# A change to a kernel

A Trainium2 kernel in Tile. Each change is traced through the code before it is run; then its result is given, and at the end why.

## The inputs

From the reference program:

~~~python
kernel_name = 'mk_conv_preact_d4_conv_nhwc96_2ac7f2'
~~~

The reference program's inputs, by name, type and shape:

~~~text
x: float32 [8, 64, 64, 96]
L0_conv_in_proj_w: float32 [384, 96]
L0_conv_conv_w: float32 [192, 1, 3, 3]
L0_conv_conv_b: float32 [192]
L0_conv_x_proj_weight: float32 [4, 38, 192]
L0_conv_dt_projs_weight: float32 [4, 192, 6]
L0_conv_dt_projs_bias: float32 [4, 192]
L0_conv_A_logs: float32 [768, 16]
L0_conv_Ds: float32 [768]
L0_conv_ln_gamma: float32 [192]
L0_conv_ln_beta: float32 [192]
L0_conv_out_proj_w: float32 [96, 192]
L1_conv_in_proj_w: float32 [384, 96]
L1_conv_conv_w: float32 [192, 1, 3, 3]
L1_conv_conv_b: float32 [192]
L1_conv_x_proj_w: float32 [4, 38, 192]
L1_conv_A_logs: float32 [4, 6]
L1_conv_Ds: float32 [4, 6, 32]
L1_conv_dt_bias: float32 [4, 6]
L1_conv_ln_w: float32 [192]
L1_conv_ln_b: float32 [192]
L1_conv_out_proj_w: float32 [96, 192]
L2_conv_in_proj_w: float32 [384, 96]
L2_conv_conv_w: float32 [192, 1, 3, 3]
L2_conv_conv_b: float32 [192]
L2_conv_x_proj_weight: float32 [4, 38, 192]
L2_conv_dt_projs_weight: float32 [4, 192, 6]
L2_conv_dt_projs_bias: float32 [4, 192]
L2_conv_A_logs: float32 [768, 16]
L2_conv_Ds: float32 [768]
L2_conv_out_norm_w: float32 [192]
L2_conv_out_norm_b: float32 [192]
L2_conv_out_proj_w: float32 [96, 192]
L3_conv_W1: float32 [384, 96]
L3_conv_b1: float32 [384]
L3_conv_W2: float32 [96, 384]
L3_conv_b2: float32 [96]
L3_conv_coef: float32 [384, 3]
~~~

## The kernel

This version passes the check below. Parts that the changes do not touch are left out, as marked.

~~~python
from contextlib import ExitStack
import numpy as np
import concourse.bass as bass
import concourse.tile as tile
from concourse import mybir
from concourse._compat import with_exitstack
F32 = mybir.dt.float32
AF = mybir.ActivationFunctionType
ALU = mybir.AluOpType
PSUM = bass.MemoryType.PSUM
DRAM = bass.MemoryType.DRAM
H = W = 64
L = H * W
DM = 96
NST = 16
RK = 6
XR = RK + 2 * NST
K = 4
LC = 512
NCH = L // LC
NCG = 6
NSG = 4
Q = 128
NQ = L // Q
HID = 384
C_IN = 0
C_XP = C_IN + 384
C_OUT = C_XP + K * 2 * XR
C_CW = C_OUT + 192
C_CB = C_CW + 18
C_D = C_CB + 2
C_G = C_D + 8
# ... lines 33 to 38 stand in the diff
K_TF = K_ID + 128
K_TB = K_TF + 128
K_UF = K_TB + 128
K_UB = K_UF + 128
# ... lines 43 to 49 stand in the diff
    tc: tile.TileContext,
    x: bass.AP,
    w0: bass.AP,
    dt0: bass.AP,
    dx0: bass.AP,
    a0: bass.AP,
    w1: bass.AP,
# ... lines 57 to 63 left out
    b3: bass.AP,
    consts: bass.AP,
    out: bass.AP,
):
    nc = tc.nc
    batch = x.shape[0]
    wp = ctx.enter_context(tc.tile_pool(name="weights", bufs=1))
    def resident(name, src, shape):
        t = wp.tile(shape, F32, name=name)
        nc.sync.dma_start(t, src)
        return t
    cst = resident("cst", consts, [128, K_ALL])
    w0s = resident("w0s", w0, [DM, C_ALL])
    a0s = resident("a0s", a0, [128, K * 24])
    w1s = resident("w1s", w1, [DM, C_ALL])
    r1s = resident("r1s", r1.partition_broadcast(128), [128, 48])
    w2s = resident("w2s", w2, [DM, C_ALL])
# ... lines 81 to 87 stand in the diff
    tris = (cst[:, K_TF : K_TF + 128], cst[:, K_TB : K_TB + 128])
    past = (cst[:, K_UF : K_UF + 128], cst[:, K_UB : K_UB + 128])
# ... lines 90 to 99 stand in the diff
        nc.scalar.activation(a, a, AF.Exp)
        nc.vector.tensor_scalar_mul(a, a, -1.0)
    def skip_sum(name, w):
        d = wp.tile([DM, 2], F32, name=name)
        nc.vector.tensor_add(d, w[:, C_D : C_D + 2], w[:, C_D + 2 : C_D + 4])
        nc.vector.tensor_add(d, d, w[:, C_D + 4 : C_D + 6])
        nc.vector.tensor_add(d, d, w[:, C_D + 6 : C_D + 8])
# ... lines 107 to 110 left out
    coef = w3bs[:, 3 * DM + 3 : 3 * DM + 12].rearrange("p (m j) -> p m j", m=3)
    lin = wp.tile([128, 3], F32, name="lin")
    nc.vector.tensor_mul(lin, coef[:, :, 2], b1)
    nc.vector.tensor_add(lin, lin, coef[:, :, 1])
    b2 = wp.tile([128, DM], F32, name="b2")
    with (
        tc.tile_pool(name="setup", bufs=2) as sp,
        tc.tile_pool(name="setup_ps", bufs=1, space=PSUM) as pp,
    ):
        wdts = []
        for i, (dtw, dtx) in enumerate(((dt0, dx0), (dt2, dx2))):
            left = sp.tile([RK, K * 192], F32, name="left")
            nc.sync.dma_start(left, dtx)
            right = sp.tile([RK, K * 192], F32, name="right")
            nc.sync.dma_start(right, dtw)
            wdt = wp.tile([DM, K, 2, 192], F32, name=f"wdt{i}")
            for k in range(K):
                pw = pp.tile([DM, 2, 192], F32, name="pw", bufs=2)
                for hf in range(2):
                    nc.tensor.matmul(
                        pw[:, hf, :],
                        left[:, k * 192 + hf * 96 : k * 192 + hf * 96 + 96],
                        right[:, k * 192 : k * 192 + 192],
                        start=True,
                        stop=True,
# ... lines 136 to 145 stand in the diff
    def group_norm(sp, pp, xs, tag):
        stats = sp.tile([DM, 8, 6], F32, name="stats")
        for j in range(8):
            nc.vector.bn_stats(stats[:, j, :], xs[:, j * 512 : (j + 1) * 512])
        mv = sp.tile([DM, 2], F32, name="mv")
        nc.vector.bn_aggr(mv, stats)
        pm = pp.tile([DM, 512], F32, name="pm", tag=tag)
        nc.tensor.matmul(pm[:, 0:1], group, mv[:, 0:1], start=True, stop=True)
        sb = sp.tile([DM, 2], F32, name="sb")
        dev = sp.tile([DM, 1], F32, name="dev")
# ... lines 156 to 159 left out
        pv = pp.tile([DM, 512], F32, name="pv", tag=tag)
        nc.tensor.matmul(pv[:, 0:1], group, dev, start=True, stop=True)
        nc.scalar.activation(dev, pv[:, 0:1], AF.Sqrt, bias=eps[:DM])
        nc.vector.reciprocal(sb[:, 0:1], dev)
        nc.vector.scalar_tensor_tensor(
            sb[:, 1:2], sb[:, 1:2], -1.0, sb[:, 0:1], ALU.mult, ALU.mult
        )
        return sb
    def load(pool, xd):
        xs = pool.tile([DM, L], F32, name="xs", bufs=1)
        for j in range(4):
            s = slice(j * 1024, (j + 1) * 1024)
            nc.sync.dma_start(xs[:, s], xd[:, s])
        return xs
    def front(sp, xd, w, u):
        with (
            tc.tile_pool(name="front", bufs=2) as fp,
            tc.tile_pool(name="front_ps", bufs=4, space=PSUM) as pp,
        ):
            xs = load(fp, xd)
            sb = group_norm(sp, pp, xs, "pf")
# ... lines 181 to 186 left out
            for j in range(8):
                xn = fp.tile([DM, 512], F32, name="xn")
                nc.gpsimd.tensor_scalar(
                    xn, xs[:, j * 512 : (j + 1) * 512], sb[:, 0:1], sb[:, 1:2], ALU.mult, ALU.add
# ... lines 191 to 213 left out
    def back(xd, w, sb, y):
        with (
            tc.tile_pool(name="back", bufs=2) as bp,
            tc.tile_pool(name="back_ps", bufs=2, space=PSUM) as pp,
        ):
            xs = load(bp, xd)
            for j in range(8):
# ... lines 221 to 228 left out
                pv = pp.tile([DM, 512], F32, name="pv")
# ... lines 230 to 271 left out
        nc.scalar.activation(v_abs, v_abs, AF.Exp, scale=-1.0)
# ... lines 273 to 277 left out
    def view(t, wh, at, n):
        if not wh:
            return t[:, at : at + n]
        return t.rearrange("p (h w) -> p w h", w=64)[:, at // 64 : (at + n) // 64, :]
    def cut(t, wh):
        return t.rearrange("p (w h) -> p w h", h=64) if wh else t
    def selective_scan(w, wdt, a, u, y):
        xproj = w[:, C_XP : C_XP + K * 2 * XR].rearrange("p (k j r) -> p k j r", k=K, j=2)
# ... lines 286 to 293 left out
        with (
            tc.tile_pool(name="dram", bufs=2, space=DRAM) as dp,
            tc.tile_pool(name="chunk", bufs=2) as cp,
            tc.tile_pool(name="soft", bufs=1) as tp,
            tc.tile_pool(name="scan", bufs=3) as gp,
            tc.tile_pool(name="state", bufs=2) as stp,
            tc.tile_pool(name="p_misc", bufs=1, space=PSUM) as pmp,
            tc.tile_pool(name="p_du", bufs=1, space=PSUM) as pup,
            tc.tile_pool(name="p_da", bufs=3, space=PSUM) as pap,
            tc.tile_pool(name="p_y", bufs=1, space=PSUM) as pyp,
            tc.manual_schedule(),
        ):
            made = {}
            def prepare(i):
                k, c = steps[i]
                wh, at = k % 2 == 1, c * LC
                uv = [view(u[:, hf, :], wh, at, LC) for hf in range(2)]
                m = made[i] = {}
                pb = pmp.tile([128, 2, LC], F32, name="pb", tag="misc")
                for hf in range(2):
                    nc.tensor.matmul(
                        pb[:32, 0, :],
                        xproj[:, k, hf, RK:XR],
                        uv[hf],
# ... lines 318 to 320 left out
                yield
                bcs = tp.tile([32, LC], F32, name="bcs")
                nc.scalar.copy(bcs, pb[:32, 0, :])
                bcd = dp.tile([32, LC], F32, name="bcd")
                nc.sync.dma_start(bcd, bcs)
                pv = pmp.tile([128, 2, LC], F32, name="pv", tag="misc")
                pv = pv[:DM]
                delta = tp.tile([DM, 2, LC], F32, name="delta")
                av = tp.tile([DM, 2, LC], F32, name="av")
                for hf in range(2):
                    for hi in range(2):
                        nc.tensor.matmul(
                            pv[:, hf, :],
                            wdt[:, k, hi, hf * 96 : hf * 96 + 96],
                            uv[hi],
# ... lines 336 to 338 left out
                    yield
                    bias = w[:, C_DTB + 2 * k + hf : C_DTB + 2 * k + hf + 1]
                    nc.scalar.activation(av[:, hf, :], pv[:, hf, :], AF.Abs, bias=bias)
                    nc.scalar.activation(delta[:, hf, :], pv[:, hf, :], AF.Relu, bias=bias)
                m["bc"] = bc = cp.tile([128, 2 * NSG, LC], F32, name="bc")
                src = bcd.rearrange("(j n) l -> n j l", n=4)
                for n in range(4):
                    nc.sync.dma_start(
                        bc[32 * n : 32 * n + 32],
                        src[n : n + 1].to_broadcast([32, 2 * NSG, LC]),
# ... lines 349 to 355 stand in the diff
                nc.scalar.activation(pv, pv, AF.Ln)
                yield
                nc.vector.tensor_sub(pv, pv, av)
                nc.vector.tensor_add(delta, delta, pv)
                dd = dp.tile([192, LC], F32, name="dd")
                m["dx"] = []
                for hf in range(2):
                    nc.sync.dma_start(dd[hf * 96 : hf * 96 + 96], delta[:, hf, :])
                    dx = cp.tile([128, 3, LC], F32, name="dx", bufs=3)
                    src = dd[hf * 96 : hf * 96 + 96].rearrange("(q c) l -> c q l", c=32)
                    for n in range(4):
                        nc.sync.dma_start(dx[32 * n : 32 * n + 32], src)
                    m["dx"].append(dx)
                m["du"] = du = tp.tile([DM, 2, LC], F32, name="du")
                for hf in range(2):
                    nc.gpsimd.tensor_mul(
                        cut(du[:, hf, :], wh), cut(delta[:, hf, :], wh), uv[hf]
# ... lines 373 to 381 stand in the diff
                for q in range(2):
                    rows = slice(32 * q, 32 * q + 32)
                    nc.tensor.matmul(
                        pu[:, q, :], sel[rows, :], m["du"][rows, hf, :], start=True, stop=True
                    )
            def decays(t):
                m, (k, _) = made[t // units], steps[t // units]
                hf, g = t % units // NSG, t % NSG
                m["da", t] = []
                for q in range(3):
                    da = pap.tile([128, LC], F32, name="da")
                    at = 3 * hf + q
                    nc.scalar.activation(
                        da, m["dx"][hf][:, q, :], AF.Exp, scale=av4[:, k, at, g : g + 1]
                    )
                    m["da", t].append(da)
            def with_b(t):
                m, g = made[t // units], t % NSG
                db = gp.tile([128, 2, LC], F32, name="db", bufs=2)
                nc.vector.tensor_mul(
                    db, m["pu"], m["bc"][:, g : g + 1, :].to_broadcast([128, 2, LC])
                )
                m["db", t] = db
# ... lines 405 to 411 stand in the diff
                hc = m.pop(("hc", t))
                if g == 0:
                    sums.append((pyp.tile([DM, LC], F32, name="py"), hf, steps[t // units]))
                for q in range(3):
                    nc.tensor.matmul(
                        sums[-1][0][32 * q : 32 * q + 32, :],
# ... lines 418 to 422 left out
            def add_y():
                py, hf, (k, c) = sums.pop(0)
                yv = view(y[:, hf, :], k % 2 == 1, c * LC, LC)
                nc.vector.tensor_add(yv, yv, cut(py, k % 2 == 1))
            parts = {}
            for i in range(len(steps)):
                for n in range(8):
                    parts.setdefault(units * (i - 1) - 3 + n, []).append(i)
            going = {}
            def prepare_parts(t):
                for i in parts.get(t, ()):
                    if i not in going:
                        going[i] = prepare(i)
                    next(going[i], None)
# ... lines 437 to 439 left out
            decays(0)
# ... lines 441 to 443 left out
            state = None
            sums = []
            for t in range(total):
# ... lines 447 to 452 left out
                last = 0 if rev else LC - 1
                way = slice(None, None, -1) if rev else slice(None)
                if j == 0:
                    before, state = state, stp.tile([128, 3 * units], F32, name="state")
                if t + 1 < total:
                    decays(t + 1)
# ... lines 459 to 461 left out
                h = gp.tile([128, 3, LC], F32, name="h", bufs=2)
                das, db, db2 = m.pop(("da", t)), m.pop(("db", t)), m.pop(("db2", t))
                for q in range(3):
                    at = 3 * j + q
                    init = 0.0 if first else before[:, at : at + 1]
                    nc.vector.tensor_tensor_scan(
                        h[:, q, way],
                        das[q][:, way],
                        db2[:, way] if q == 2 else db[:, q, way],
                        init,
                        ALU.mult,
                        ALU.add,
                    )
                nc.scalar.copy(state[:, 3 * j : 3 * j + 3], h[:, :, last])
                if t > NSG and g == 1:
                    add_y()
                hc = gp.tile([128, 3, LC], F32, name="hc", bufs=2)
                nc.gpsimd.tensor_mul(
                    hc, h, m["bc"][:, NSG + g : NSG + g + 1, :].to_broadcast([128, 3, LC])
# ... lines 481 to 483 left out
                if t > 0:
                    total_y(t - 1)
                m["hc", t] = hc
                prepare_parts(t)
            total_y(total - 1)
            add_y()
# ... lines 490 to 513 stand in the diff
                            uv = [u[:, hf, c * Q : (c + 1) * Q] for hf in range(2)]
                        else:
                            uc = cp.tile([DM, 2, Q], F32, name="uc")
                            for hf in range(2):
                                nc.gpsimd.tensor_copy(
                                    cut(uc[:, hf, :], True), view(u[:, hf, :], True, c * Q, Q)
                                )
                            uv = [uc[:, hf, :] for hf in range(2)]
                        pt = ptp.tile([128, 192], F32, name="pt")
                        for hf in range(2):
                            nc.tensor.transpose(
                                pt[:, hf * 96 : hf * 96 + 96], uv[hf], ident[:DM, :DM]
# ... lines 526 to 542 stand in the diff
                        nc.vector.tensor_add(
                            t1[:, :, i, :],
                            xd[:, :, i, 0:RK],
                            bias.unsqueeze(1).to_broadcast([128, NQ, RK]),
                        )
                    nc.scalar.activation(dt, t1, AF.Relu)
                    nc.scalar.activation(t1, t1, AF.Abs)
                    softplus(t1, dt, t2)
# ... lines 551 to 667 stand in the diff
            sb = front(lp, xd, w, u)
            y = lp.tile([DM, 2, L], F32, name="y")
            for hf in range(2):
                nc.gpsimd.tensor_scalar_mul(y[:, hf, :], u[:, hf, :], d[:, hf : hf + 1])
            scan(u, y)
            back(xd, w, sb, y)
    def spectral_layer(xd, dst):
        with tc.tile_pool(name="spec", bufs=1) as lp, tc.tile_pool(name="spec2", bufs=2) as sp:
            xs = load(lp, xd)
            xn = lp.tile([DM, L], F32, name="xn")
            xt = lp.tile([64, 64, DM], F32, name="xt", tag="turn")
            x1 = lp.tile([64, 128, DM], F32, name="x1")
            g = lp.tile([128, 128, DM], F32, name="g")
            with tc.tile_pool(name="ps0", bufs=4, space=PSUM) as pp:
                sb = group_norm(lp, pp, xs, "t")
                for j in range(8):
                    s = slice(j * 512, (j + 1) * 512)
                    nc.gpsimd.tensor_scalar(
                        xn[:, s], xs[:, s], sb[:, 0:1], sb[:, 1:2], ALU.mult, ALU.add
                    )
                for h0 in range(0, 64, 4):
                    pt = pp.tile([64, 4, DM], F32, name="pt", tag="t")
                    for i in range(4):
                        nc.tensor.transpose(
                            pt[:, i, :], xn[:, (h0 + i) * 64 : (h0 + i) * 64 + 64], ident[:DM, :DM]
                        )
                    nc.vector.tensor_copy(xt[:, h0 : h0 + 4, :], pt)
                for c0 in range(0, DM, 4):
                    pt = pp.tile([64, 4, 128], F32, name="pt", tag="t")
                    for i in range(4):
                        nc.tensor.matmul(pt[:, i, :], xt[:, :, c0 + i], up, start=True, stop=True)
                    dv = x1[:, :, c0 : c0 + 4].rearrange("p w c -> p c w")
                    if c0 % 8:
                        nc.scalar.copy(dv, pt)
                    else:
                        nc.vector.tensor_copy(dv, pt)
            with (
                tc.tile_pool(name="ps1", bufs=2, space=PSUM) as pp,
                tc.tile_pool(name="ps3", bufs=3, space=PSUM) as ph,
            ):
                for w0_ in range(0, 128, 4):
# ... lines 709 to 711 left out
                    x2 = sp.tile([DM, 4 * 128], F32, name="x2")
                    nc.scalar.copy(x2, p2.rearrange("p a b -> p (a b)"))
                    f = sp.tile([128, 3, 4 * 128], F32, name="f")
                    for m in range(3):
# ... lines 716 to 719 left out
                        nc.scalar.activation(
# ... lines 721 to 723 left out
                            scale=coef[:, m, 2:3],
                            bias=lin[:, m : m + 1],
# ... lines 726 to 742 left out
            with tc.tile_pool(name="ps2", bufs=3, space=PSUM) as pp:
# ... lines 744 to 753 left out
                for h0 in range(0, 64, 4):
# ... lines 755 to 757 left out
                    for i in range(4):
                        nc.tensor.transpose(
                            p7[:, i, :], xs[:, (h0 + i) * 64 : (h0 + i) * 64 + 64], ident[:DM, :DM]
                        )
                    res = sp.tile([64, 4, DM], F32, name="res")
                    nc.scalar.copy(res, p7)
                    nc.vector.tensor_add(res, res, p6)
                    nc.sync.dma_start(dst[:, h0 : h0 + 4, :], res)
    with tc.For_i(0, batch, 1) as b:
        xd = xp.tile([DM, L], F32, name="xd")
        with (
            tc.tile_pool(name="load", bufs=1) as lp,
            tc.tile_pool(name="load_ps", bufs=2, space=PSUM) as pp,
        ):
# ... lines 772 to 777 left out
            for j in range(8):
                pt = pp.tile([DM, 4, 128], F32, name="pt")
                for i in range(4):
                    nc.tensor.transpose(pt[:, i, :], tok[:, 4 * j + i, :], ident)
                xs = lp.tile([DM, 512], F32, name="xs", bufs=2)
                nc.vector.tensor_copy(xs, pt.rearrange("p a b -> p (a b)"))
                nc.sync.dma_start(xd[:, j * 512 : (j + 1) * 512], xs)
        mamba_layer(xd, w0s, dsum[0], lambda u, y: selective_scan(w0s, wdts[0], a0s, u, y))
        mamba_layer(xd, w1s, dsum[1], lambda u, y: chunked_scan(w1s, u, y))
        mamba_layer(xd, w2s, dsum[2], lambda u, y: selective_scan(w2s, wdts[1], a2s, u, y))
        dst = out[bass.ds(b, 1)].rearrange("b h w c -> (b h) w c").rearrange("h w c -> w h c")
        spectral_layer(xd, dst)
def _constants():
    c = np.zeros((128, K_ALL), np.float64)
    m = np.arange(128)
    r, s = m[:, None], m[None, :]
    c[:DM, K_SEL : K_SEL + 128] = r[:DM] % 32 == s % 32
    c[:, K_RED : K_RED + 32] = r % 32 == s[:, :32]
    c[:, K_ID : K_ID + 128] = r == s
    c[:, K_TF : K_TF + 128] = r <= s
# ... lines 798 to 803 stand in the diff
    keep_dn = np.where(f < 32, 1.0, np.where(f == 32, 0.5, 0.0))
    wave = np.cos(2 * np.pi * (m[:, None, None] * (m[None, :, None] - m[None, None, :]) % 128) / 128)
    low_up = np.einsum("k,kij->ij", keep_up, wave) / 128
    low_dn = np.einsum("k,kij->ij", keep_dn, wave) / 128
    c[:64, K_UP : K_UP + 128] = 2 * low_up[:, ::2].T
    c[:, K_DN : K_DN + 64] = low_dn[::2, :].T
    return c.astype(np.float32)
def _halves(v):
    v = np.asarray(v)
    lead = v.shape[:-1]
    v = v.reshape(*lead, 2, DM)
    return np.moveaxis(v, -1, 0).reshape(DM, -1)
def _pack(in_proj, conv_w, conv_b, x_proj, ds, gamma, beta, out_proj, dt_bias=None):
    xproj = np.asarray(x_proj).reshape(K, XR, 2, DM).transpose(3, 0, 2, 1).reshape(DM, -1)
    conv = np.asarray(conv_w).reshape(2, DM, 9).transpose(1, 0, 2).reshape(DM, -1)
    parts = [
        np.asarray(in_proj).T,
        xproj,
        np.asarray(out_proj).reshape(DM, 2, DM).transpose(2, 1, 0).reshape(DM, -1),
        conv,
        _halves(conv_b),
        _halves(np.asarray(ds).reshape(K, 192)),
        _halves(gamma),
        _halves(beta),
        np.zeros((DM, 8), np.float32) if dt_bias is None else _halves(dt_bias),
    ]
    return np.ascontiguousarray(np.concatenate(parts, axis=1))
def _arrays(inputs):
    i = {k: np.asarray(v) for k, v in inputs.items()}
    def selective(p, gamma, beta):
# ... lines 834 to 844 left out
        dtw = np.ascontiguousarray(i[p + "dt_projs_weight"].transpose(2, 0, 1).reshape(RK, K * 192))
        dtx = np.ascontiguousarray(
            i[p + "x_proj_weight"][:, :RK].transpose(1, 0, 2).reshape(RK, K * 192)
# ... lines 848 to 890 left out
def kernel(**inputs):
# ... lines 892 to 895 left out
    for name, a in _arrays(inputs).items():
        a = np.ascontiguousarray(a)
        arrays[f"in_{name}_dram"] = a
        args.append(
            nc.dram_tensor(
# ... lines 901 to 904 left out
    args.append(nc.dram_tensor("out_0_dram", shape, F32, kind="ExternalOutput").ap())
# ... lines 906 to 909 left out
~~~

## The check

Each version is built for the chip and then run in the instruction-level simulator with its race detector on. The run must end, and the outputs must be finite and agree with the reference within bounds. A version can fail by a data race, a semaphore race, a deadlock, NaN or inf, wrong values, a read of memory that it has not written, or a refusal by the build. The simulator fills memory that was never written with NaN and refuses most reads of bytes that still belong to an earlier tile. Tile gives a tile its slot at its first write; tiles of one tag take their slots in the order in which the code first writes them, while other ready work may be reordered; a deadlock over slots is found when the kernel is built.

## Change 1, to the kernel above

~~~diff
--- before.py
+++ after.py
@@ -33,6 +33,7 @@
 C_B = C_G + 2
 C_DTB = C_B + 2
 C_ALL = C_DTB + 8
+LWC = 6 * RK + 2
 K_SEL = 0
 K_RED = K_SEL + 128
 K_ID = K_RED + 32
@@ -43,7 +44,11 @@
 K_GRP = K_UB + 128
 K_UP = K_GRP + 96
 K_DN = K_UP + 128
-K_ALL = K_DN + 64
+K_LW = K_DN + 64
+K_DIA = K_LW + 2 * LWC
+K_S6 = K_DIA + 6
+K_BLK = K_S6 + 4 * 96
+K_ALL = K_BLK + 192
 @with_exitstack
 def tile_vision_stack(
     ctx: ExitStack,
@@ -81,7 +86,6 @@
     a2s = resident("a2s", a2, [128, K * 24])
     w3as = resident("w3as", w3a, [DM, HID])
     w3bs = resident("w3bs", w3b, [128, 3 * DM + 12])
-    b3s = resident("b3s", b3.partition_broadcast(128), [128, DM])
     sel = cst[:DM, K_SEL:K_RED]
     red = cst[:, K_RED:K_ID]
     ident = cst[:, K_ID : K_ID + 128]
@@ -90,10 +94,14 @@
     group = cst[:DM, K_GRP : K_GRP + 96]
     up = cst[:64, K_UP : K_UP + 128]
     down = cst[:, K_DN : K_DN + 64]
+    lw_fixed = cst[:, K_LW : K_LW + 2 * LWC].rearrange("p (i r) -> p i r", i=2)
+    heads = cst[:, K_DIA : K_DIA + RK]
+    sel6 = cst[:, K_S6 : K_S6 + 4 * 96].rearrange("p (j m) -> p j m", j=4)
+    block = cst[:DM, K_BLK : K_BLK + 192]
     eps = wp.tile([128, 1], F32, name="eps")
     nc.vector.memset(eps, 1e-5)
-    ones = wp.tile([128, 128], F32, name="ones")
-    nc.vector.memset(ones, 1.0)
+    one = wp.tile([128, 1], F32, name="one")
+    nc.vector.memset(one, 1.0)
     avg = wp.tile([DM, DM], F32, name="avg")
     nc.vector.memset(avg, 1.0 / 192)
     for a in (a0s, a2s, r1s[:, 24:48]):
@@ -136,10 +144,12 @@
                     )
                 nc.vector.tensor_copy(wdt[:, k, :, :], pw)
             wdts.append(wdt)
+        b3s = sp.tile([128, DM], F32, name="b3s")
+        nc.sync.dma_start(b3s, b3.partition_broadcast(128))
         pb = pp.tile([128, DM], F32, name="pb")
         for m in range(3):
             c0 = sp.tile([128, 128], F32, name="c0")
-            nc.vector.tensor_scalar_mul(c0, ones, coef[:, m, 0:1])
+            nc.vector.tensor_copy(c0, coef[:, m, 0:1].to_broadcast([128, 128]))
             nc.tensor.matmul(pb, c0, w2t[:, m, :], start=(m == 0), stop=(m == 2))
         nc.vector.tensor_add(b2, pb, b3s)
     xp = ctx.enter_context(tc.tile_pool(name="residual", bufs=1, space=DRAM))
@@ -349,7 +359,7 @@
                     )
                 yield
                 nc.scalar.activation(av, av, AF.Exp, scale=-1.0)
-                nc.scalar.activation(pv, av, AF.Identity, bias=ones[:DM, 0:1])
+                nc.scalar.activation(pv, av, AF.Identity, bias=one[:DM])
                 yield
                 nc.vector.scalar_tensor_tensor(av, pv, -1.0, av, ALU.add, ALU.subtract)
                 yield
@@ -373,9 +383,10 @@
                     )
                 dud = dp.tile([32, 2, LC], F32, name="dud")
                 nc.sync.dma_start(dud, du[64:96])
-                m["du2"] = du2 = cp.tile([128, 2, LC], F32, name="du2")
-                for n in range(4):
-                    nc.sync.dma_start(du2[32 * n : 32 * n + 32], dud)
+                m["du2"] = [cp.tile([128, LC], F32, name="du2", bufs=3) for _ in range(2)]
+                for hf in range(2):
+                    for n in range(4):
+                        nc.sync.dma_start(m["du2"][hf][32 * n : 32 * n + 32], dud[:, hf, :])
             def spread(t):
                 m, hf = made[t // units], t % units // NSG
                 m["pu"] = pu = pup.tile([128, 2, LC], F32, name="pu")
@@ -405,7 +416,7 @@
             def with_b2(t):
                 m, hf, g = made[t // units], t % units // NSG, t % NSG
                 db = gp.tile([128, LC], F32, name="db2")
-                nc.gpsimd.tensor_mul(db, m["du2"][:, hf, :], m["bc"][:, g, :])
+                nc.gpsimd.tensor_mul(db, m["du2"][hf], m["bc"][:, g, :])
                 m["db2", t] = db
             def total_y(t):
                 m, hf, g = made[t // units], t % units // NSG, t % NSG
@@ -490,24 +501,29 @@
     def chunked_scan(w, u, y):
         xproj = w[:, C_XP : C_XP + K * 2 * XR].rearrange("p (k j r) -> p k j r", k=K, j=2)
         for o in range(2):
-            with (
-                tc.tile_pool(name="order", bufs=1) as op,
-                tc.tile_pool(name="chunk1", bufs=2) as cp,
-                tc.tile_pool(name="state1", bufs=3) as stp,
-            ):
+            with tc.tile_pool(name="order", bufs=1) as op:
                 xt = op.tile([128, NQ, 192], F32, name="xt")
-                xd = op.tile([128, NQ, 2, XR], F32, name="xd")
+                xd = op.tile([128, NQ, 2, RK + NST], F32, name="xd")
                 dt = op.tile([128, NQ, 2, RK], F32, name="dt")
-                dt_a = op.tile([128, NQ, 2, RK], F32, name="dt_a")
-                e_cum = op.tile([128, NQ, 2, RK], F32, name="e_cum")
+                lw = op.tile([128, 2, NQ, LWC], F32, name="lw")
                 d_end = op.tile([128, NQ, 2, RK], F32, name="d_end")
-                e_all = op.tile([128, NQ, 2, RK], F32, name="e_all")
-                t1 = op.tile([128, NQ, 2, RK], F32, name="t1")
-                t2 = op.tile([128, NQ, 2, RK], F32, name="t2")
+                crw = op.tile([DM, 2, 2, RK, NST], F32, name="crw")
+                for i in range(2):
+                    nc.gpsimd.tensor_copy(
+                        lw[:, i, :, :], lw_fixed[:, i : i + 1, :].to_broadcast([128, NQ, LWC])
+                    )
+                    for hf in range(2):
+                        nc.gpsimd.tensor_copy(
+                            crw[:, i, hf, :, :],
+                            xproj[:, o + 2 * i, hf, RK + NST : XR]
+                            .unsqueeze(1)
+                            .to_broadcast([DM, RK, NST]),
+                        )
                 with (
+                    tc.tile_pool(name="turn", bufs=2) as cp,
                     tc.tile_pool(name="pt", bufs=2, space=PSUM) as ptp,
                     tc.tile_pool(name="px", bufs=2, space=PSUM) as pxp,
-                    tc.tile_pool(name="pc", bufs=1, space=PSUM) as pcp,
+                    tc.tile_pool(name="pc", bufs=2, space=PSUM) as pcp,
                 ):
                     for c in range(NQ):
                         if o == 0:
@@ -526,17 +542,19 @@
                             )
                         nc.scalar.copy(xt[:, c, :], pt)
                         if c % 4 == 0:
-                            px = pxp.tile([128, 4, 2, XR], F32, name="px")
+                            px = pxp.tile([128, 4, 2, RK + NST], F32, name="px")
                         for hf in range(2):
                             nc.tensor.matmul(
                                 px[:, c % 4, :, :],
                                 uv[hf],
-                                xproj[:, o::2, hf, :],
+                                xproj[:, o::2, hf, : RK + NST],
                                 start=(hf == 0),
                                 stop=(hf == 1),
                             )
                         if c % 4 == 3:
                             nc.vector.tensor_copy(xd[:, c - 3 : c + 1, :, :], px)
+                    t1 = cp.tile([128, NQ, 2, RK], F32, name="t1", bufs=1)
+                    t2 = cp.tile([128, NQ, 2, RK], F32, name="t2", bufs=1)
                     for i in range(2):
                         k = o + 2 * i
                         bias = r1s[:, k * RK : (k + 1) * RK]
@@ -551,117 +569,226 @@
                     for i in range(2):
                         k = o + 2 * i
                         a = r1s[:, 24 + k * RK : 24 + (k + 1) * RK]
+                        dt_a = lw[:, i, :, RK : 2 * RK]
                         nc.vector.tensor_mul(
-                            dt_a[:, :, i, :],
-                            dt[:, :, i, :],
-                            a.unsqueeze(1).to_broadcast([128, NQ, RK]),
+                            dt_a, dt[:, :, i, :], a.unsqueeze(1).to_broadcast([128, NQ, RK])
                         )
-                        pc = pcp.tile([128, NQ, RK], F32, name="pc", bufs=2)
-                        nc.tensor.matmul(pc, tris[i], dt_a[:, :, i, :], start=True, stop=True)
-                        nc.scalar.activation(e_cum[:, :, i, :], pc, AF.Exp)
-                        pe = pcp.tile([128, NQ, RK], F32, name="pe", bufs=2)
-                        nc.tensor.matmul(pe, past[i], dt_a[:, :, i, :], start=True, stop=True)
+                        pe = pcp.tile([128, NQ, RK], F32, name="pe")
+                        nc.tensor.matmul(pe, past[i], dt_a, start=True, stop=True)
                         nc.scalar.activation(d_end[:, :, i, :], pe, AF.Exp)
                     nc.vector.tensor_mul(d_end, d_end, dt)
-                    pa = pcp.tile([128, NQ, 2, RK], F32, name="pa", tag="pc", bufs=2)
-                    nc.tensor.matmul(pa, ones, dt_a, start=True, stop=True)
-                    nc.scalar.activation(e_all, pa, AF.Exp)
                 with (
-                    tc.tile_pool(name="p_bc", bufs=1, space=PSUM) as pbp,
-                    tc.tile_pool(name="p_cb", bufs=1, space=PSUM) as pcb,
+                    tc.tile_pool(name="quad", bufs=3) as qp,
+                    tc.tile_pool(name="chunk1", bufs=2) as cp,
+                    tc.tile_pool(name="state1", bufs=2) as stp,
+                    tc.tile_pool(name="p_quad", bufs=2, space=PSUM) as pqp,
                     tc.tile_pool(name="p_seg", bufs=2, space=PSUM) as psg,
-                    tc.tile_pool(name="p_yc", bufs=1, space=PSUM) as pyc,
+                    tc.tile_pool(name="p_y", bufs=1, space=PSUM) as pyp,
                     tc.tile_pool(name="p_st", bufs=1, space=PSUM) as pst,
+                    tc.manual_schedule(),
                 ):
-                    for i in range(2):
+                    quads = {}
+                    def quad(i, base):
                         k = o + 2 * i
-                        state = None
-                        order = range(NQ) if i == 0 else range(NQ - 1, -1, -1)
-                        for n, c in enumerate(order):
-                            if n % 4 == 0:
-                                base = c - c % 4
-                                uv = [
-                                    view(u[:, hf, :], o == 1, base * Q, 4 * Q) for hf in range(2)
-                                ]
-                                bc = cp.tile([NST, 2, 4 * Q], F32, name="bc")
-                                for m in range(2):
-                                    pb = pbp.tile([NST, 4 * Q], F32, name="pb")
-                                    at = RK + NST * m
-                                    for hf in range(2):
-                                        nc.tensor.matmul(
-                                            pb,
-                                            xproj[:, k, hf, at : at + NST],
-                                            uv[hf],
-                                            start=(hf == 0),
-                                            stop=(hf == 1),
-                                        )
-                                    nc.scalar.copy(bc[:, m, :], pb)
-                            here = slice((c % 4) * Q, (c % 4) * Q + Q)
-                            cb = pcb.tile([128, Q], F32, name="cb")
+                        m = quads[i, base] = {}
+                        uv = [view(u[:, hf, :], o == 1, base * Q, 4 * Q) for hf in range(2)]
+                        pb = pqp.tile([128, 4 * Q], F32, name="pb", tag="quad")
+                        for hf in range(2):
                             nc.tensor.matmul(
-                                cb, bc[:, 0, here], bc[:, 1, here], start=True, stop=True
+                                pb[:NST],
+                                xproj[:, k, hf, RK : RK + NST],
+                                uv[hf],
+                                start=(hf == 0),
+                                stop=(hf == 1),
                             )
-                            cbm = cp.tile([128, Q], F32, name="cbm")
-                            nc.vector.tensor_mul(cbm, cb, tris[i])
-                            r = cp.tile([128, RK, Q], F32, name="r")
+                        bt = cp.tile([NST, 4 * Q], F32, name="bt")
+                        nc.scalar.copy(bt, pb[:NST])
+                        yield
+                        pr = pqp.tile([128, 4 * Q], F32, name="pr", tag="quad")
+                        for hf in range(2):
+                            nc.tensor.matmul(
+                                pr[:DM],
+                                crw[:, i, hf, :, :].rearrange("p h n -> p (h n)"),
+                                uv[hf],
+                                start=(hf == 0),
+                                stop=(hf == 1),
+                            )
+                        cr = cp.tile([DM, 4 * Q], F32, name="cr")
+                        nc.scalar.copy(cr, pr[:DM])
+                        yield
+                        pl = pqp.tile([128, 2, 256], F32, name="pl", tag="quad")
+                        for j in range(4):
+                            for part, at in ((0, RK), (1, 0)):
+                                nc.tensor.matmul(
+                                    pl[32 * j : 32 * j + 32, part, :Q],
+                                    lw[:, i, base + j, at : at + 32],
+                                    tris[i],
+                                    start=True,
+                                    stop=True,
+                                )
+                        m["lr"] = lr = qp.tile([128, 2, Q], F32, name="lr")
+                        nc.scalar.copy(lr, pl[:, :, :Q])
+                        yield
+                        m["rr"] = rr = qp.tile([128, RK, Q], F32, name="rr")
+                        nc.gpsimd.tensor_mul(
+                            rr,
+                            lr[:, 1:2, :].to_broadcast([128, RK, Q]),
+                            heads.unsqueeze(2).to_broadcast([128, RK, Q]),
+                        )
+                        cb = pqp.tile([128, 4, Q], F32, name="cb", tag="quad")
+                        for j in range(4):
+                            here = slice(j * Q, j * Q + Q)
+                            nc.tensor.matmul(
+                                cb[:, j, :], bt[:, here], cr[:NST, here], start=True, stop=True
+                            )
+                        m["cbm"] = cbm = qp.tile([128, 4, Q], F32, name="cbm", bufs=4)
+                        nc.vector.tensor_mul(
+                            cbm, cb, tris[i].unsqueeze(1).to_broadcast([128, 4, Q])
+                        )
+                        yield
+                        pd = pqp.tile([128, 4, Q], F32, name="pd", tag="quad")
+                        for j in range(4):
+                            nc.tensor.matmul(
+                                pd[:DM, j, :], sel6[:, j, :], lr[:, 0, :], start=True, stop=True
+                            )
+                        m["ec"] = ec = qp.tile([DM, 4, Q], F32, name="ec")
+                        nc.scalar.activation(ec, pd[:DM], AF.Exp)
+                        yield
+                        m["ce"] = ce = qp.tile([DM, 4, Q], F32, name="ce", bufs=4)
+                        nc.gpsimd.tensor_mul(ce, ec, cr.rearrange("p (j t) -> p j t", j=4))
+                    items = []
+                    for n in range(NQ):
+                        items += [(0, n), (1, NQ - 1 - n)]
+                    states = [None, None]
+                    live = {}
+                    def by_head(v, n):
+                        return v.unsqueeze(2).to_broadcast([128, RK, n])
+                    def sums(n):
+                        for e in (n, n + 1):
+                            i, c = items[e]
+                            live[e] = it = {"sg": psg.tile([128, 2, 4, Q], F32, name="sg")}
+                            if e + 2 < len(items):
+                                it["bw"] = bw = cp.tile([128, RK, NST], F32, name="bw", bufs=4)
+                                nc.gpsimd.tensor_mul(
+                                    bw,
+                                    xd[:, c, i, RK : RK + NST]
+                                    .unsqueeze(1)
+                                    .to_broadcast([128, RK, NST]),
+                                    by_head(d_end[:, c, i, :], NST),
+                                )
+                        for p in range(2):
+                            for e in (n, n + 1):
+                                i, c = items[e]
+                                m, j = quads[i, c - c % 4], c % 4
+                                rows = slice(32 * j, 32 * j + 32)
+                                nc.tensor.matmul(
+                                    live[e]["sg"][:, p, :3, :],
+                                    m["lr"][rows, 0, :],
+                                    m["rr"][rows, 3 * p : 3 * p + 3, :],
+                                    start=True,
+                                    stop=True,
+                                )
+                    def decays(n):
+                        st = pst.tile([DM, 2, 192], F32, name="st")
+                        for e in (n, n + 1):
+                            i, c = items[e]
+                            it = live[e]
+                            it["wt"] = wt = cp.tile([128, RK, Q], F32, name="wt", bufs=4)
+                            sg = it.pop("sg")[:, :, :3, :]
+                            nc.scalar.activation(sg, sg, AF.Abs)
+                            nc.scalar.activation(
+                                wt.rearrange("p (a h) t -> p a h t", a=2), sg, AF.Exp, scale=-1.0
+                            )
+                            it["xdt"] = xdt = cp.tile([128, RK, 32], F32, name="xdt", bufs=4)
                             nc.gpsimd.tensor_mul(
-                                r,
-                                tris[i].unsqueeze(1).to_broadcast([128, RK, Q]),
-                                dt_a[:, c, i, :].unsqueeze(2).to_broadcast([128, RK, Q]),
+                                xdt,
+                                xt[:, c, :].rearrange("p (h d) -> p h d", h=RK),
+                                by_head(dt[:, c, i, :], 32),
                             )
-                            wt = cp.tile([128, RK, Q], F32, name="wt")
-                            for p in range(2):
-                                hs = slice(3 * p, 3 * p + 3)
-                                sg = psg.tile([128, 3, Q], F32, name="sg")
-                                nc.tensor.matmul(sg, past[i], r[:, hs, :], start=True, stop=True)
-                                nc.scalar.activation(wt[:, hs, :], sg, AF.Exp)
+                            if "bw" in it:
+                                it["st"] = st[:, i, :]
+                                nc.tensor.matmul(
+                                    st[:, i, :],
+                                    it["bw"].rearrange("p h n -> p (h n)"),
+                                    xt[:, c, :],
+                                    start=True,
+                                    stop=True,
+                                )
+                    def weights(n):
+                        for e in (n, n + 1):
+                            i, c = items[e]
+                            m, j, it = quads[i, c - c % 4], c % 4, live[e]
                             nc.vector.tensor_mul(
-                                wt, wt, cbm.unsqueeze(1).to_broadcast([128, RK, Q])
+                                it["wt"],
+                                it["wt"],
+                                m["cbm"][:, j : j + 1, :].to_broadcast([128, RK, Q]),
                             )
-                            xc = xt[:, c, :].rearrange("p (h d) -> p h d", h=RK)
-                            def by_head(v, rows=128):
-                                return v.unsqueeze(2).to_broadcast([rows, RK, 32])
-                            xdt = cp.tile([128, RK, 32], F32, name="xdt")
-                            nc.gpsimd.tensor_mul(xdt, xc, by_head(dt[:, c, i, :]))
-                            yp = pyc.tile([128, RK, 32], F32, name="yp")
-                            for hd in range(RK):
-                                nc.tensor.matmul(
-                                    yp[:, hd, :], wt[:, hd, :], xdt[:, hd, :], start=True, stop=True
-                                )
-                            yc = cp.tile([128, RK, 32], F32, name="yc")
-                            if state is None:
-                                nc.vector.tensor_copy(yc, yp)
-                            else:
-                                yi = pyc.tile([128, RK, 32], F32, name="yi")
-                                nc.tensor.matmul(
-                                    yi, bc[:, 1, here], state, start=True, stop=True
-                                )
-                                nc.vector.tensor_mul(yc, yi, by_head(e_cum[:, c, i, :]))
-                                nc.vector.tensor_add(yc, yc, yp)
-                            if n + 1 < NQ:
-                                xde = cp.tile([128, RK, 32], F32, name="xde")
-                                nc.gpsimd.tensor_mul(xde, xc, by_head(d_end[:, c, i, :]))
-                                sp = pst.tile([NST, RK, 32], F32, name="sp")
-                                nc.tensor.matmul(
-                                    sp, xd[:, c, i, RK : RK + NST], xde, start=True, stop=True
-                                )
-                                before, state = state, stp.tile([NST, RK, 32], F32, name="state")
-                                if before is None:
-                                    nc.vector.tensor_copy(state, sp)
+                            it["before"] = states[i]
+                            if "st" in it:
+                                new = stp.tile([DM, 192], F32, name=f"state{i}")
+                                if states[i] is None:
+                                    nc.vector.tensor_mul(new, it["st"], block)
                                 else:
-                                    nc.vector.tensor_mul(
-                                        state, before, by_head(e_all[:NST, c, i, :], NST)
+                                    own = stp.tile([DM, 192], F32, name=f"own{i}", bufs=1)
+                                    nc.vector.tensor_mul(own, it["st"], block)
+                                    last = Q - 1 if i == 0 else 0
+                                    nc.vector.scalar_tensor_tensor(
+                                        new,
+                                        states[i],
+                                        m["ec"][:, j, last : last + 1],
+                                        own,
+                                        ALU.mult,
+                                        ALU.add,
                                     )
-                                    nc.vector.tensor_add(state, state, sp)
-                            yt = pyc.tile([DM, 2, Q], F32, name="yt")
-                            ycf = yc.rearrange("p h d -> p (h d)")
+                                states[i] = new
+                    def outputs(n):
+                        py = pyp.tile([DM, 2, 2, Q], F32, name="py")
+                        for e in (n, n + 1):
+                            i, c = items[e]
+                            m, j, it = quads[i, c - c % 4], c % 4, live[e]
+                            it["py"] = py[:, i, :, :]
                             for hf in range(2):
-                                nc.tensor.transpose(
-                                    yt[:, hf, :], ycf[:, hf * 96 : hf * 96 + 96], ident
-                                )
+                                for q in range(3):
+                                    h = 3 * hf + q
+                                    nc.tensor.matmul(
+                                        py[32 * q : 32 * q + 32, i, hf, :],
+                                        it["xdt"][:, h, :],
+                                        it["wt"][:, h, :],
+                                        start=True,
+                                        stop=it["before"] is None,
+                                    )
+                                if it["before"] is not None:
+                                    nc.tensor.matmul(
+                                        py[:, i, hf, :],
+                                        it["before"][:, 96 * hf : 96 * hf + 96],
+                                        m["ce"][:, j, :],
+                                        start=False,
+                                        stop=True,
+                                    )
+                    def add_y(n):
+                        for e in (n, n + 1):
+                            i, c = items[e]
+                            py = live.pop(e)["py"]
                             for hf in range(2):
                                 yv = view(y[:, hf, :], o == 1, c * Q, Q)
-                                nc.vector.tensor_add(yv, yv, cut(yt[:, hf, :], o == 1))
+                                nc.vector.tensor_add(yv, yv, cut(py[:, hf, :], o == 1))
+                    parts = {}
+                    for p in range(NQ // 4):
+                        for i, base in ((0, 4 * p), (1, NQ - 4 - 4 * p)):
+                            for n in range(6):
+                                parts.setdefault(4 * p - 5 + i + n // 2, []).append((i, base))
+                    going = {}
+                    for n in range(-5, NQ + 1):
+                        for f, at in ((add_y, n - 1), (decays, n + 1), (weights, n + 1)):
+                            if 0 <= at < NQ:
+                                f(2 * at)
+                        for key in parts.get(n, ()):
+                            if key not in going:
+                                going[key] = quad(*key)
+                            next(going[key], None)
+                        for f, at in ((outputs, n), (sums, n + 2)):
+                            if 0 <= at < NQ:
+                                f(2 * at)
     def mamba_layer(xd, w, d, scan):
         with tc.tile_pool(name="layer", bufs=1) as lp:
             u = lp.tile([DM, 2, L], F32, name="u")
@@ -798,6 +925,14 @@
     c[:, K_TB : K_TB + 128] = r >= s
     c[:, K_UF : K_UF + 128] = r > s
     c[:, K_UB : K_UB + 128] = r < s
+    for i, edge in enumerate((0, 127)):
+        c[edge, K_LW + i * LWC : K_LW + i * LWC + RK] = -1
+        c[edge, K_LW + i * LWC + 2 * RK : K_LW + i * LWC + 3 * RK] = 1
+    h = np.arange(RK)
+    c[:, K_DIA : K_DIA + RK] = (m[:, None] % 32 < 2 * RK) & (m[:, None] % 32 % RK == h)
+    for j in range(4):
+        c[:, K_S6 + 96 * j : K_S6 + 96 * j + 96] = r == 32 * j + s[:, :96] // NST
+    c[:DM, K_BLK : K_BLK + 192] = r[:DM] // NST == np.arange(192)[None, :] // 32
     c[:DM, K_GRP : K_GRP + 96] = (r[:DM] // 3 == s[:, :DM] // 3) / 3.0
     f = np.minimum(m, 128 - m)
     keep_up = np.where(f <= 32, 1.0, 0.0)
~~~

### Trace

1. The hunks, in order.
 - Constants: `LWC = 38`; `K_LW`, `K_DIA`, `K_S6`, `K_BLK` add 76+6+384+192 = 658 columns to `cst`.
 - Setup: `b3s` moves into pool `sp`; `ones` becomes `one` [128,1]; `c0` becomes a broadcast copy.
 - `prepare`: the bias uses `one[:DM]`; `du2` becomes two [128,LC] tiles on three slots; `with_b2` follows.
 - `chunked_scan`, first phase: `xd` is cut to 22 columns, `lw` and `crw` are added, `e_cum` and `e_all` go, `pc` holds only `pe`.
 - Second phase: new pools, `quad` generator, `sums`, `decays`, `weights`, `outputs`, `add_y`, under `tc.manual_schedule()`.
 - `_constants` fills the new columns.

2. Setup. `c0` takes `coef[:, m, 0:1].to_broadcast([128, 128])`, the same value as 1.0 times coef. `b3s` is filled by DMA before `tensor_add(b2, pb, b3s)`. `one` is memset before use, and every printed use of `ones` is replaced. Closed.

3. `du2`. The generator has seven yields, so `prepare(i)` ends at t = 8(i-1)+4 if `units` is 8. Its second half needs the slot of step i-1's first half. That half's last reader is `with_b2(8(i-1)+3)`, whose product the scan at t = 8(i-1)+3 already took. `dx` lives on three slots in the same way. Closed.

4. Decay algebra. Part 0 takes `lw` columns 6..37: six of `dt_a`, six edge ones, then zeros. Part 1 takes 0..31: six of -1 at the edge, `dt_a`, ones, zeros. `tris` has row 0 all ones forward and row 127 all ones backward, so each edge column yields a constant. Rows 0-5 give cum[s]·(-1), rows 6-11 give 1·cum[t]; `heads` removes rows 12 and up. Thus `sg` = cum[t]-cum[s]. For the kept triangle this is the old segment sum, nonpositive if a is negative (`tensor_scalar_mul(a, a, -1.0)` after Exp). Abs, then Exp with scale -1, restores it, and bounds the masked part at 1, so no inf times zero. Closed.

5. State and output. `bw`ᵀ·`xt` is [96,192], and `block` keeps row head = column head. `sel6` picks row 32j+h for partitions (h n), so `ec` = exp(cum). Its last column is 127 forward, 0 backward, the whole chunk's decay. `ce` = `ec`·C, and `before`ᵀ·`ce` is the carried term. `cb` takes `cr[:NST]`, C for head 0. Values agree.

6. PSUM space: `p_quad` 2, `p_seg` 2×2, `p_y` 1, `p_st` 1 = 8 banks. First phase: 2+2+2 = 6. Each `sg[:, p, :3, :]` is 384 columns in its own bank, as dimension p steps 2 KiB. Fits.

7. Does a start flag clear a live sum in `py`? For one (i, hf), three start matmuls go to quadrants 0, 1, 2. Then the 96-partition `start=False` one adds on columns just marked. The next hf's start clears bits but not data, and that sum is complete. The Trainium skill's PSUM page states this zero region. Closed.

8. Row tiles. `m["lr"][rows, 0, :]` has 32 rows at 32j. Items e and e+1 use j and 3-j, a different row tile, but into different `sg` tiles, for each p. The skill's PSUM page makes two row tiles in one bank the hazard; here both writers of one bank are never pending together, since ACT reads each `sg` before reuse. `pl` column tiles 0..96 use K=128. Legal starts.

9. Operands. GpSimd instructions read `lr`, `heads`, `ec`, `cr`, `xd`, `xt`, `dt`, all SBUF. VectorE takes `it["st"]` with `block`, or `cb` with `tris`: one PSUM input each. The in-place Abs writes fp32 in PSUM. All 128 partitions of `pl[:, :, :Q]` are written; the unused fourth column group of `sg` is never read. In the last pair `st` is neither written nor read. Closed.

10. SBUF in bytes. Weights: `cst` 7008, w0s-w2s 11040, a 768, r1s 192, w3 2752, eps/one 64, avg 384, dsum 96, lin 32, b2 384, wdt 12288 = 35008. Selective scan: +65536 (u, y), +288 small, bc 32768, dx 18432, du2 6144, soft 14336, db 8192, db2 6144, h 12288, hc 12288, state 192 = 211616. The limit is about 212992, and this is below the former total (about 211872).
 Chunked: 100832 + order 44544 + quad 34816 + chunk1 25088 + state1 4608 = 209888. It fits. Spectral: 35008+155936+4096+12288+3072 = 210400 in printed tiles, grown by about 1.8 KB; some lines are left out there.

11. Generator timing. Six parts, two per trip. For p=1: i=0 at n=-1,0,1 and i=1 at n=0,1,2. `sums(4)` is at n=2, after the parts. `weights(4)` is at n=3. Every quad is ready before use; for the last, p=7, i=1 ends at n=26 and `sums(28)` is at n=26. Closed.

12. Slots of `state{i}`, two each. At n=1 `weights(2)` writes S2 while S0 is still to be read by `outputs(1)` and S1 is live. The write on DVE therefore waits for matmuls that stand later in the code. Is that a cycle? PE before `outputs(1)` runs pd, pl, cb; their slots are freed by ACT or by earlier DVE work. `outputs(1)` needs `wt` from `weights(1)` and the `py` slot freed by `add_y(0)`, both ahead on DVE. So with order kept per engine it drains.
 Trip n=4: pl, cb, pb, pr. `cb` is held until `cbm`, which is behind S5 on DVE. pl, pb and pr can pass through the other slot, freed by ACT copies, as slots come from a free pool. PE reaches `outputs(4)`. No cycle per engine; one strict order over all engines would stall.

13. `lr` and `rr`, three slots. The fourth (p=1, i=1) is written at n=1, and its slot's last reader `sums(3)` is on PE later in that trip. PE needs pd, cb (slot freed by `ec` on ACT ahead of `lr`), `outputs(1)`, and `sg` slots freed by `decays(2)`. None waits on the new `lr`. The `bw` queued behind `rr` is not needed by `sums(3)`. It drains too.
 `cbm` and `ce` have four: with three, `cbm` would wait on a later DVE reader. `ec` has three, and its reader `weights(3)` precedes part 4 at n=2. `wt` and `xdt` have four for two live pairs. Closed.

14. The arithmetic, banks and operands close. The riskiest access is the S(n+1) write on two slots; it closes by `outputs(n)` being reachable on PE without it, if `manual_schedule` fixes order only per engine. Should the builder demand one global order, a build deadlock would come first. Spectral space is the lesser risk. The forecast is a pass.

Verdict before the run: it passes the check (chance of passing: 69 in 100).

### Result

The version passed the check. It also gave the right result on a Trainium2 chip.

## Why change 1 passed

A near version deadlocked:

~~~text
DeadlockException: Deadlock detected!
Tile cbm_8501 (needed by I-8502, InstTensorTensor from kernel.py::644) is waiting for a slot of tag 'cbm' (without tag= or offset=, a tile's tag is its name) of pool 'quad' (bufs=3); all of that tag's slots are held by cbm_8272, cbm_8311, cbm_8412.
Tile py_8566 (needed by I-8567, InstMatmult from kernel.py::752) is waiting for a slot of tag 'py' (without tag= or offset=, a tile's tag is its name) of pool 'p_y' (bufs=1); all of that tag's slots are held by py_8503.
[cut]
~~~

From that version to this one (the hunks that bear on the fault; 8 others are left out):

~~~diff
--- before.py
+++ after.py
@@ -503,5 +504,5 @@
             with tc.tile_pool(name="order", bufs=1) as op:
                 xt = op.tile([128, NQ, 192], F32, name="xt")
-                xd = op.tile([128, NQ, 2, XR], F32, name="xd")
+                xd = op.tile([128, NQ, 2, RK + NST], F32, name="xd")
                 dt = op.tile([128, NQ, 2, RK], F32, name="dt")
                 lw = op.tile([128, 2, NQ, LWC], F32, name="lw")
@@ -641,5 +642,5 @@
                                 cb[:, j, :], bt[:, here], cr[:NST, here], start=True, stop=True
                             )
-                        m["cbm"] = cbm = qp.tile([128, 4, Q], F32, name="cbm")
+                        m["cbm"] = cbm = qp.tile([128, 4, Q], F32, name="cbm", bufs=4)
                         nc.vector.tensor_mul(
                             cbm, cb, tris[i].unsqueeze(1).to_broadcast([128, 4, Q])
@@ -648,12 +649,11 @@
                         pd = pqp.tile([128, 4, Q], F32, name="pd", tag="quad")
                         for j in range(4):
-                            rows = slice(32 * j, 32 * j + 32)
                             nc.tensor.matmul(
-                                pd[:DM, j, :], sel6[rows, :], lr[rows, 0, :], start=True, stop=True
+                                pd[:DM, j, :], sel6[:, j, :], lr[:, 0, :], start=True, stop=True
                             )
                         m["ec"] = ec = qp.tile([DM, 4, Q], F32, name="ec")
                         nc.scalar.activation(ec, pd[:DM], AF.Exp)
                         yield
-                        m["ce"] = ce = qp.tile([DM, 4, Q], F32, name="ce")
+                        m["ce"] = ce = qp.tile([DM, 4, Q], F32, name="ce", bufs=4)
                         nc.gpsimd.tensor_mul(ce, ec, cr.rearrange("p (j t) -> p j t", j=4))
                     items = []
~~~

The tightest place is the fourth `cbm`. It is written on VectorE at trip 1 (second quad of `i` = 1). The oldest `cbm` is last read by `weights(3)`, which stands on VectorE at trip 2. Under `manual_schedule` an engine cannot pass its own earlier instruction, so three slots close a cycle. `bufs=4` removes it: the fifth `cbm` comes at trip 4, after that reader.

The near run shows this. `cbm_8501` waits while three tiles hold all slots. `py_8566` waits for `py_8503`, most likely because `add_y(1)`, its reader, is queued on VectorE behind that `cbm` write. The rule comes from the code's order and the message.

`ce` has the same shape. Its fourth write, on GpSimd at trip 2, would with three slots wait for `outputs(3)`. That stands on PE behind `st` matmuls needing `bw`, which is queued behind `ce`. That cycle is derived, not run alone.

The added slots need room: with the old 38-column `xd` the chunked sum would be 209888 + 4096 = 213984 bytes, above about 212992.

The near `pd` matmuls also used four row tiles into one bank, which the Trainium skill's PSUM page warns about; the new one contracts all 128 rows. That hazard is separate from the deadlock, and its effect was not run.

The trace in hindsight. Step 13 decided it: with three slots "`cbm` would wait on a later DVE reader", which is the near version's deadlock. It gave no reason for `ce`. Step 12 rested on a guess that slots come from a free pool and that `manual_schedule` keeps order only per engine; the pass settles that this build drains. Step 10's totals recount exactly (211616, 209888, 210400), and the left-out spectral lines evidently fit. Step 3 took `units` as 8 and relied on left-out calls of `with_b2`. Step 8 treated `sg` and `pl` but passed over `pd`, where the full 128-row contraction avoids row tiles sharing a bank.

To carry over. When a manually scheduled pipeline prepares tiles ahead, find for each tag the trip of the write that reuses a slot and the trip of that slot's last reader. If that reader is later on the writer's own engine, or depends on work queued behind the write, that order deadlocks; one more slot removed the cycle here, and with it the space must be summed again.
